# A change to a kernel

A Trainium2 kernel in raw Bass. Each change is traced through the code before it is run; then its result is given, and at the end why.

## The inputs

From the reference program:

~~~python
kernel_name = 'mk_gnn_resnorm_d2_gnn_r8_fd6dff'
_drawn_inputs = setup_inputs
def setup_inputs(seed: int=0):
    np.random.seed(seed)
    _w = jnp.asarray
    def _rec_inputs():
        import jax
        import jax.numpy as jnp
        _gk = jax.random.key(seed)
        x = -0.0009044 + 1 * jax.random.normal(jax.random.fold_in(_gk, 1), (12500, 16), jnp.float32)
        src = jax.random.randint(jax.random.fold_in(_gk, 2), (400000,), 0, 12500, jnp.int32)
        dst = jax.random.randint(jax.random.fold_in(_gk, 3), (400000,), 0, 12500, jnp.int32)
        _o = jnp.argsort(dst, stable=True)
        src = src[_o]
        dst = dst[_o]
        edge_attr_16 = 0.000189758 + 1.00013 * jax.random.normal(jax.random.fold_in(_gk, 11), (400000, 16), jnp.float32)
        edge_attr_2 = jax.random.uniform(jax.random.fold_in(_gk, 12), (400000, 2), jnp.float32, 0.0, 1)
        return (x, src, dst, edge_attr_16, edge_attr_2)
    x, src, dst, edge_attr_16, edge_attr_2 = _rec_inputs()
    def _L0_gnn_setup():
        import jax, jax.numpy as jnp
        import numpy as np
        N_NODES = 12500
        N_EDGES = 400000
        N_CH = 16
        DT_MIN, DT_MAX = (0.01, 2.0)
        EPS = 1e-06
        key = jax.random.key(seed)
        k1, k2, k3 = jax.random.split(key, 3)
        u = jax.random.normal(k1, (N_NODES, N_CH), dtype=jnp.float32)
        edge_index = jax.random.randint(k2, (2, N_EDGES), 0, N_NODES, dtype=jnp.int64)
        edge_attr = jax.random.uniform(k3, (N_EDGES, 2), dtype=jnp.float32)
        dt = jnp.full((1,), 0.2, dtype=jnp.float32)
        g = jnp.full((1,), 9.81, dtype=jnp.float32)
        return {'u': u, 'edge_index': edge_index, 'edge_attr': edge_attr, 'dt': dt, 'g': g}
    _L0_gnn_all = _L0_gnn_setup()
    _L0_gnn_in = {k: v for k, v in _L0_gnn_all.items() if k in ('dt', 'g')}
    del _L0_gnn_all
    def _L1_gnn_setup():
        import jax, jax.numpy as jnp
        import numpy as np
        N_NODES = 12500
        N_EDGES = 400000
        D_FEAT = 16
        key = jax.random.key(seed)
        k1, k2, k3 = jax.random.split(key, 3)
        x = jax.random.normal(k1, (N_NODES, D_FEAT), dtype=jnp.float32)
        edge_index = jax.random.randint(k2, (2, N_EDGES), 0, N_NODES, dtype=jnp.int64)
        edge_attr = jax.random.normal(k3, (N_EDGES, D_FEAT), dtype=jnp.float32)
        return {'x': x, 'edge_index': edge_index, 'edge_attr': edge_attr}
    _L1_gnn_all = _L1_gnn_setup()
    _L1_gnn_in = {k: v for k, v in _L1_gnn_all.items() if k in ()}
    del _L1_gnn_all
    return {'x': x, 'src': src, 'dst': dst, 'edge_attr_16': edge_attr_16, 'edge_attr_2': edge_attr_2, 'L0_gnn_dt': _L0_gnn_in['dt'], 'L0_gnn_g': _L0_gnn_in['g']}
def setup_inputs(seed=0):
    import zlib
    import numpy as np
    out = dict(_drawn_inputs(seed))
    spreads = {}
    factors = {}
    for name, (base, spread) in spreads.items():
        noise = np.random.default_rng([zlib.crc32(name.encode()), seed]).standard_normal(out[name].shape)
        drawn = base * np.exp(spread * noise) if base else spread * noise
        out[name] = jnp.asarray(drawn.astype(out[name].dtype))
    for name, factor in factors.items():
        out[name] = (out[name] * factor).astype(out[name].dtype)
    return out
~~~

## The kernel

This version passes the check below. Parts that the changes do not touch are left out, as marked.

~~~python
import concourse.bass as bass
from concourse import mybir
from contextlib import ExitStack
def gnn_kernel(nc, x, src, dst, edge_attr_16, edge_attr_2, dt_in, g_in, out):
    f32, bf16, f16, i32 = mybir.dt.float32, mybir.dt.bfloat16, mybir.dt.float16, mybir.dt.int32
    ALU = mybir.AluOpType
    ACT = mybir.ActivationFunctionType
    AX = mybir.AxisListType.X
    ds = bass.ds
    P = 128
    NODES, F = x.shape
    EDGES = src.shape[0]
    J = 25
    CH = P * J
    C = EDGES // CH
    assert C * CH == EDGES and C % 2 == 1 and C <= P and C >= 7
    LO = P // F
    HI = -(-NODES // LO)
    HB = -(-HI // 32) * 8
    HCOL = 4 * HB
    WIN = 112
    SPL = 3
    HLV = 2
    V = 2 * F + 2
    ONE = V - 1
    PADN = NODES + 140
    XR = 125
    XC = NODES // XR
    HT = -(-HI // P)
    FULLH = NODES // LO // P
    SIXTEENS = XR // 16 * 16
    RING, LEAD = 13, 12
    assert XR == C
    assert NODES <= 1 << 14 and WIN == 16 * 7
    EPS = 1e-5
    xparts_d = nc.dram_tensor("xparts_d", [PADN, SPL * F], bf16, kind="Internal").ap()
    rel_d = nc.dram_tensor("rel_d", [C, CH], f16, kind="Internal").ap()
# ... lines 38 to 42 left out
    with ctx:
        def sb(name, shape, dt):
            return ctx.enter_context(nc.sbuf_tensor(name, shape, dt))
        def pb(name, shape, dt):
            return ctx.enter_context(nc.psum_tensor(name, shape, dt))
        def sem(name):
            return ctx.enter_context(nc.semaphore(name))
# ... lines 50 to 60 left out
        more_rel = sb("more_rel", [P, J], f32)
# ... lines 62 to 69 left out
        SPREAD = J * HLV * LO * F
# ... lines 71 to 76 left out
        left = sb("left", [P, J, ONE], f32)
        pay = sb("pay", [P, J, F + 1], f32)
        parts = sb("parts", [P, J, SPL, V], bf16)
        halves = sb("halves", [P, J, HLV, F], f16)
# ... lines 81 to 97 left out
        before = sb("before", [P, P], f32)
# ... lines 99 to 112 left out
        PER = 10
        TPB = 512 * 4 // (P * 2)
# ... lines 115 to 119 left out
        CLEAR = (2 * XC * F, 2 * XC * F + CH)
# ... lines 121 to 137 left out
        dve_step = sem("dve_step")
# ... lines 139 to 181 left out
        more_b = sem("more_b")
        more_dhot = sem("more_dhot")
        more_sum = sem("more_sum")
        x_fin_clear = sem("x_fin_clear")
        x_fin_loaded = sem("x_fin_loaded")
        src_done = sem("src_done")
        src_in = [sem("src_in_act"), sem("src_in_dve")]
        centred = sem("centred")
        squared = sem("squared")
        fin_dst = sem("fin_dst")
        fin_count = sem("fin_count")
        attr_ready = sem("attr_ready")
        fin_ps = sem("fin_ps")
        fin_free = sem("fin_free")
        var_ready = sem("var_ready")
        std_ready = sem("std_ready")
        out_ready = sem("out_ready")
        out_done = sem("out_done")
        block = ctx.enter_context(nc.Block())
        PAIRS = (C - 3) // 2
        def bc(ap, axis, n):
            u = ap.unsqueeze(axis)
            shape = list(u.shape)
            shape[axis] = n
            return u.to_broadcast(shape)
        def later(base, g, first):
            return nc.s_assert_within(base + (g - first + 1) * WIN, 0, NODES - 1,
                                      skip_runtime_bounds_check_because="windows are counted up to the one that holds the greatest dst")
        def further_span(eng, c):
            return nc.values_load_multi_w_load_instructions(more_tab[0:1, ds(c, 2)], engines=[eng.engine], min_val=0, max_val=C * (NODES // WIN))[1]
        def further_in(eng, span, body):
            first, last = span
            with eng.If(last > first):
                with eng.Fori(first, last) as g:
                    body(g, first)
        HALF = LO // 2
        turned_src = ps_src[:, :, :].rearrange("p q (h m) -> p (q h) m", m=P)
        def fin_bank(h, half):
            return [ps_x[:, 0, :], ps_x[:, 1, :], ps_x[:, 2, :], ps_w][h % 2 * 2 + half]
        big = fin_mem
        NF = HT * P
        sum_f = big[:, 0:HT * LO * V].rearrange("p (h l v) -> p h l v", h=HT, l=LO)
        rest_v = hi_hot[:, :, :].rearrange("p r c -> p (r c)").bitcast(f32)
        src_t = rest_v[:, 0:HCOL]
        u_all = rest_v[:, HCOL:HCOL + NF].rearrange("p (h m) -> p h m", h=HT)
        tmp_all = rest_v[:, HCOL + NF:HCOL + 2 * NF].rearrange("p (h m) -> p h m", h=HT)
        attr = dst_hots[:, :].bitcast(f32)[:, 0:NF].rearrange("p (h m) -> p h m", h=HT)
        known = nodes_mem[:, :].bitcast(f32)[:, 0:NF].rearrange("p (h m) -> p h m", h=HT)
        stat = big[:, HT * LO * V:HT * LO * V + 5 * HT * LO]
        H2 = HT // 2
        def stats(q, i=None):
            lo, hi = {None: (0, HT), 0: (0, H2), 1: (H2, HT)}[i]
            return stat[:, q * HT * LO + lo * LO:q * HT * LO + hi * LO]
        assert H2 <= 8 and HT - H2 <= 8
        TURN_AT, PART_AT = 3, 7
        TAIL = NODES * F - FULLH * P * P
        TROW, TCOL = TAIL // P, TAIL % P
        SUM_AT, ROWS_AT = 11, 0
        FIVES = J // 5
        EARLY = 3
        LATE_AT = {2: 1, 3: 1, 8: 2}
        PIECES = {0: ["x_of_dst"], 1: ["x_in", "rel2"], 4: ["window"], 5: ["diff", "dst_hot"], 6: ["attr_left", "dst_hot"], 7: ["pay", "lo"],
                  8: ["dst_hot"], 9: ["scale", "dst_hot"], 10: ["scaled", "attr_parts"], 11: ["left", "dst_hot"], 12: ["parts"], 14: ["dst_rel"],
                  15: ["spread"], 16: ["spread"], 18: ["spread"], 19: ["spread"], 22: ["spread"], 23: ["spread"], 24: ["slope"]}
        FIRST_PIECES = {0: ["dst_rel", "slope"]}
        SECOND_PIECES = {0: ["attr_left", "rel2"] + ["dst_hot"] * 5 + ["attr_parts", "dst_rel", "x_of_dst", "x_in", "lo", "diff", "pay", "scale", "scaled", "left", "parts",
                            "slope"] + ["spread"] * 6}
        FIRST_HALF = ["dst_rel", "slope"]
        A_STEPS, B_STEPS, W_STEPS = 2, 19, 1
        NSTEP = A_STEPS + B_STEPS + W_STEPS
        HOTS_FREE, HOTS_READY = 5, 2
        def slot(j):
            return j % RING
        @block.sync
        def _(sp):
            def load_src(c, b):
                sp.dma_start(src_i[:, b, :], src_v[ds(c, 1), :, :].rearrange("o p j -> (o p) j")).then_inc(src_loaded[b], 16)
            def load_dst(c, b):
                sp.dma_start(dst_i[:, b, :], dst_v[ds(c, 1), :, :].rearrange("o p j -> (o p) j")).then_inc(dst_loaded[b], 16)
            def load_a2(c, b):
                sp.dma_start(a2[:, b, :], a2_v[ds(c, 1), :, :].rearrange("o p j -> (o p) j")).then_inc(a2_loaded[b], 16)
            def load_a16(c, b):
                sp.dma_start(a16[:, b, :], a16_v[ds(c, 1), :, :].rearrange("o p j -> (o p) j")).then_inc(a16_loaded[b], 16)
            def load_rel(c):
                sp.dma_start(rel_all[:, :, :].rearrange("p j e -> p (j e)"), rel_d[ds(c, 1), :].to_broadcast([P, CH])).then_inc(rel_loaded, 16)
            def load_window(c):
                base = sp.value_load(base_tab[0:1, ds(c, 1)], min_val=0, max_val=NODES - 1)
                sp.dma_start(xwin[0:WIN, :], xparts_d[ds(base, WIN), :]).then_inc(win_loaded, 16)
            load_src(0, 0)
            dst_rows = dst.rearrange("(c e) -> c e", e=CH)
            sp.dma_start(dst_all[0:SIXTEENS, :], dst_rows[0:SIXTEENS, :]).then_inc(dst_all_loaded, 16)
            sp.dma_start(dst_all[SIXTEENS:C, :], dst_rows[SIXTEENS:C, :]).then_inc(dst_all_loaded, 16)
            load_dst(0, 0)
            load_src(1, 1)
            load_a2(0, 0)
            load_a16(0, 0)
            load_dst(1, 1)
            load_a2(1, 1)
            load_a16(1, 1)
            sp.wait_ge(rel_ready, 1)
            sp.dma_start(rel_d[0:SIXTEENS, :], rel_split[0:SIXTEENS, :]).then_inc(rel_stored, 16)
            sp.dma_start(rel_d[SIXTEENS:C, :], rel_split[SIXTEENS:C, :]).then_inc(rel_stored, 16)
            sp.wait_ge(rel_stored, 32)
            load_rel(0)
            sp.wait_ge(xparts_stored, 64)
            sp.wait_ge(tables_ready, 1)
            load_window(0)
            def reload_src(n, b):
                sp.wait_ge(pay_ready if isinstance(n, int) and n == 0 else lo_ready, n + 1)
                load_src(n + 2, b)
            def reload_edges(m, b):
                sp.wait_ge(dst_rel_ready, m + 1)
                load_dst(m + 2, b)
                sp.wait_ge(x_dst_ready, m + 1)
                load_window(m + 1)
                sp.wait_ge(node_diff_ready, m + 2)
                sp.sem_inc(rel_begun, 1)
                load_rel(m + 2)
                sp.wait_ge(slope_ready, m + 1)
                load_a2(m + 2, b)
                sp.wait_ge(attr_left_ready, m + 1)
                load_a16(m + 2, b)
            sp.wait_ge(node_diff_ready, 1)
# ... lines 305 to 336 left out
        def _(pool):
# ... lines 338 to 341 left out
            def gather(k, b, pace=None, first=None):
                pool.wait_ge(src_loaded[b], k * 16 + 16)
                pool.sem_inc(gather_begun, 1)
                for j in range(J):
                    if pace is not None and j % GROUP == 0:
                        pool.wait_ge(hi_hot_free, pace + j)
                        pool.sem_inc(gather_begun, 1)
                    if first is not None and j % GROUP == 0 and first[j // GROUP] is not None:
                        pool.wait_ge(*first[j // GROUP])
                        pool.sem_inc(gather_begun, 1)
# ... lines 352 to 354 left out
            AHEAD, GROUP = 10, 5
# ... lines 356 to 366 left out
        def _(act):
# ... lines 368 to 386 left out
            def take_turned():
                for q in range(3):
                    nc.scalar.copy(further_node[0:WIN, q * TPB:(q + 1) * TPB, :], turned[0:WIN, q * TPB:(q + 1) * TPB, :])
                return nc.scalar.copy(further_node[0:WIN, J - 1, :], turned_last[0:WIN, :])
            def further_rows(n):
                base = act.value_load(base_tab[0:1, ds(n, 1)], min_val=0, max_val=NODES - 1)
                span = further_span(act, n)
                def more(g, first):
                    act.wait_ge(more_x, g + 1)
                    act.dma_start(xwin_more[0:WIN, :], xparts_d[ds(later(base, g, first), WIN), :]).then_inc(more_loaded, 16)
                    act.wait_ge(more_turned, g + 1)
                    take_turned().then_inc(more_evac, 1)
                further_in(act, span, more)
            def finish(n, k, b, first=False):
                further_rows(n)
                if not first:
                    attr_parts(n, k, b)
                if isinstance(n, int) and n == 0:
                    act.wait_ge(lo_ready, 1)
                    nc.scalar.copy(lo_rows[:, :, :, :], bc(lo_hot[:, :, :], 3, F)).then_inc(lo_rows_ready, 1)
                act.wait_ge(pay_ready, n + 1)
                nc.scalar.copy(parts[:, :, 0, 0:F + 1], pay[:, :, :]).then_inc(part0_ready, 1)
                act.wait_ge(scaled_ready, n + 1)
                if not (isinstance(n, int) and n == 0):
                    act.wait_ge(spread_ready, n * FIVES)
                nc.scalar.copy(halves[:, :, 0, :], scaled[:, :, :]).then_inc(half0_ready, 1)
                act.wait_ge(left_ready, n + 1)
                nc.scalar.copy(parts[:, :, 1, 0:F + 1], left[:, :, 0:F + 1]).then_inc(part1_ready, 1)
                if not (isinstance(n, int) and n == 0):
                    act.wait_ge(lo_ready, n + 1)
                    nc.scalar.copy(lo_rows[:, :, :, :], bc(lo_hot[:, :, :], 3, F)).then_inc(lo_rows_ready, 1)
            def attr_parts(m, k, b, first=False):
                act.wait_ge(a16_loaded[b], k * 16 + 16)
                if not first:
                    act.wait_ge(window_done, m)
                nc.scalar.copy(parts[:, :, 0, F + 1:2 * F + 1], a16[:, b, :].rearrange("p (j f) -> p j f", f=F)).then_inc(attr0_ready, 1)
                act.wait_ge(attr_left_ready, m + 1)
                nc.scalar.copy(parts[:, :, 1, F + 1:2 * F + 1], left[:, :, F + 1:2 * F + 1]).then_inc(attr1_ready, 1)
            def node_hot(m, b):
                act.wait_ge(rel_loaded, m * 16 + 16)
                if not (isinstance(m, int) and m == 0):
                    act.wait_ge(x_dst_ready, m)
                nc.scalar.activation(node_of_dst[:, :, :], rel_all[:, :, :], ACT.Abs, bias=row_neg[:, 0:1], scale=1.0).then_inc(node_diff_ready, 1)
                act.wait_ge(node_diff_ready, m + 1)
                nc.scalar.activation(node_of_dst[:, :, :], node_of_dst[:, :, :], ACT.Relu, bias=ones[:, 0:1], scale=-1.0).then_inc(node_hot_ready, 1)
# ... lines 432 to 454 left out
            def half(t, i):
                return t[:, 0:H2, :] if i == 0 else t[:, H2:HT, :]
# ... lines 457 to 464 left out
        def _(pe):
# ... lines 466 to 472 left out
            def turn(hots):
                for j in range(J):
                    last = nc.tensor.transpose(turned[0:WIN, j, :] if j < 3 * TPB else turned_last[0:WIN, :], hots[:, j, :], ident_b[:, :])
                return last
            def take_row(nodes, window, j):
                return nc.tensor.matmul(ps_x[:, j // PER, (j % PER) * SPL * F:(j % PER + 1) * SPL * F],
                                        nodes[0:WIN, j, :], window, start=True, stop=True)
            def take_rows(nodes, window):
                for j in range(J):
                    last = take_row(nodes, window, j)
                return last
            def take_sum(hots, j):
                return nc.tensor.matmul(ps_w[0:SPL * V, 0:WIN], parts[:, j, :, :].rearrange("p k v -> p (k v)"),
                                        hots[:, j, :], start=(j == 0), stop=(j == J - 1))
            def sums(hots):
                for j in range(J):
                    last = take_sum(hots, j)
                return last
            def x_of_dst(m):
                pe.wait_ge(win_loaded, m * 16 + 16)
                pe.wait_ge(node_hot_ready, m + 1)
                take_rows(node_of_dst, xwin[0:WIN, :]).then_inc(x_dst_ready, 1)
            def further_rows(n):
                span = further_span(pe, n)
                def more(g, first):
                    pe.wait_ge(more_hot, g + 1)
                    turn(more_node).then_inc(more_turned, 1)
                    pe.wait_ge(more_loaded, g * 16 + 16)
                    pe.wait_ge(more_evac, g + 1)
                    take_rows(further_node, xwin_more[0:WIN, :]).then_inc(more_x, 1)
                further_in(pe, span, more)
                return span
            def window_sums(n, span, first=False):
                pe.wait_ge(dst_hot_ready, n + 1)
                pe.wait_ge(parts_ready, n + 1)
                if not first:
                    pe.wait_ge(win_added, n)
                sums(dst_of_node).then_inc(win_sum_ready, 1)
                further_sums(span)
            def further_sums(span):
                def more(g, first):
                    pe.wait_ge(more_dhot, g + 1)
                    sums(more_node).then_inc(more_sum, 1)
                further_in(pe, span, more)
            def first_matmul(out_bank, weights, moving, stop):
                return nc.tensor.matmul(out_bank, weights, moving, start=False, stop=stop)
            def matmul_again(out_bank, weights, moving, stop):
                return nc.tensor.add_instruction(mybir.InstMatmult(
                    name=nc.get_next_instruction_name(), engine=pe.engine, start_tensor_calc=False, stop_tensor_calc=stop,
                    tile_size=(P, P), tile_position=(0, 0), ldweights=False,
                    ins=[pe.lower_ap(moving), pe.lower_ap(weights)], outs=[pe.lower_ap(out_bank)]))
            def tile(c, j, stop, does_sums, does_rows):
                if j % HOTS_READY == 0:
                    pe.wait_ge(hi_hot_ready, c * J + j + min(HOTS_READY, J - j))
                for k in range(HLV):
                    weights = spread[:, j, k, :, :].rearrange("p l f -> p (l f)")
                    for q in range(4):
                        last = (matmul_again if q else first_matmul)(ps_src[:, q, 0:HB], weights, hi_hot[:, slot(j), q * HB:(q + 1) * HB],
                                                                     stop and k == HLV - 1)
                    if k == HLV - 1:
                        last.then_inc(hi_hot_free, 1)
                    first, count = (0, 1) if k == 0 else (1, 2)
                    for s in range((j - SUM_AT) * 3 + first, (j - SUM_AT) * 3 + first + count):
                        if does_sums and 0 <= s < J:
                            one = take_sum(dst_of_node, s)
                            if s == J - 1:
                                one.then_inc(win_sum_ready, 1)
                    r = (j - ROWS_AT) * 2 + k
                    if does_rows and 0 <= r < J:
                        one = take_row(node_of_dst, xwin[0:WIN, :], r)
                        if r == J - 1:
                            one.then_inc(x_dst_ready, 1)
            def turn_sums(h):
                n = min(P, HCOL - h * P)
                if h == 0:
                    pe.wait_ge(win_added, C)
                if h >= 2:
                    pe.wait_ge(fin_free, h - 1)
                for l in range(LO):
                    last = nc.tensor.transpose(fin_bank(h, l // HALF)[0:n, (l % HALF) * SPL * V:(l % HALF + 1) * SPL * V],
                                               dst_sum[0:SPL * V, h * P * LO + l:h * P * LO + l + (n - 1) * LO + 1:LO],
                                               ident[0:SPL * V, 0:SPL * V])
                last.then_inc(fin_dst, 1)
            def stage(c, finish, begin):
                if finish:
                    span = further_rows(c + 1)
                for j in range(J):
                    if j % 5 == 0:
                        pe.wait_ge(spread_ready, c * FIVES + (j // 5 + 1))
                    if j == SUM_AT and finish:
                        pe.wait_ge(dst_hot_ready, c + 2)
                        pe.wait_ge(parts_ready, c + 2)
                        pe.wait_ge(win_added, c + 1)
                    if j == ROWS_AT and begin:
                        pe.wait_ge(win_loaded, c * 16 + 48)
                        pe.wait_ge(node_hot_ready, c + 3)
                        pe.wait_ge(x_dst_added, c + 2)
                    tile(c, j, not finish and j == J - 1, finish, begin)
                    if j == SUM_AT + (J - 1) // 3 and finish:
                        further_sums(span)
                    if not finish and 0 <= j - TURN_AT < HT:
                        turn_sums(j - TURN_AT)
            pe.wait_ge(tables_ready, 1)
            x_of_dst(0)
            span = further_rows(0)
            pe.wait_ge(x_dst_added, 1)
            x_of_dst(1)
            window_sums(0, span, first=True)
            with pe.Fori(0, C - 2) as i:
# ... lines 582 to 593 left out
        def _(dve):
            v = nc.vector
            count = [0]
            def step(ins):
                count[0] += 1
                ins.then_inc(dve_step, 1)
            def settle(base=0):
                dve.wait_ge(dve_step, base + count[0])
            v.memset(zeros[:, :], 0.0).then_inc(zeros_ready, 1)
            step(v.memset(ones[:, :], 1.0))
# ... lines 604 to 614 left out
            v.tensor_scalar(row_neg[:, :], row_i[:, :], -1.0, None, ALU.mult).then_inc(row_neg_ready, 1)
            settle()
            step(v.memset(lim[:, 3:4], EPS))
            step(v.memset(parts[:, :, 0, ONE:ONE + 1], 1.0))
            step(v.tensor_scalar(ident[:, :], col_f[:, :], row_f[:, 0:1], None, ALU.is_equal))
            step(v.tensor_scalar(ident_b[:, :], col_f[:, :], row_f[:, 0:1], None, ALU.is_equal))
            step(v.tensor_scalar(before[:, :], col_f[:, :], row_f[:, 0:1], None, ALU.is_gt))
            settle()
            xr = x_rows.rearrange("p (n f) -> p n f", f=F)
            dve.wait_ge(x_loaded, 32)
            dve.wait_ge(xpart0_ready, 1)
            v.tensor_tensor(x_rest, xr, x_split[:, :, 0, :], ALU.subtract).then_inc(xrest_ready, 1)
            dve.wait_ge(dst_all_loaded, 32)
            step(v.tensor_reduce(lim[0:C, 0:1], dst_all, AX, ALU.min))
            dve.wait_ge(xrest_ready, 1)
            dve.wait_ge(xpart1_ready, 1)
            v.tensor_tensor(x_split[:, :, 2, :], x_rest, x_split[:, :, 1, :], ALU.subtract).then_inc(xparts_ready, 1)
            settle()
            v.tensor_scalar(rel_split.rearrange("c (j p) -> c j p", p=P), dst_all.rearrange("c (p j) -> c j p", j=J),
                            lim[0:C, 0:1], None, ALU.subtract).then_inc(rel_ready, 1)
            v.tensor_reduce(lim[0:C, 1:2], dst_all, AX, ALU.max).then_inc(dst_max_ready, 1)
            dve.wait_ge(dst_max_ready, 1)
            step(v.tensor_tensor(more_i[0:C, 0:1], lim[0:C, 1:2], lim[0:C, 0:1], ALU.subtract))
            step(v.tensor_scalar(base_diag[0:C, 0:C], ident[0:C, 0:C], lim[0:C, 0:1], None, ALU.mult))
            settle()
            step(v.tensor_single_scalar(more_i[0:C, 1:2], more_i[0:C, 0:1], 4, ALU.arith_shift_right))
            settle()
            step(v.tensor_single_scalar(more_i[0:C, 0:1], more_i[0:C, 1:2], 9363, ALU.mult))
            settle()
            step(v.tensor_single_scalar(more_i[0:C, 1:2], more_i[0:C, 0:1], 16, ALU.arith_shift_right))
            settle()
            v.tensor_copy(more_f[0:C, :], more_i[0:C, 1:2]).then_inc(tab_sum, 1)
            dve.wait_ge(tab_sum, 2)
            step(v.tensor_copy(base_tab[0:1, 0:C], ps_w[0:1, 0:C]))
            step(v.tensor_copy(more_tab[0:1, 0:C + 1], ps_w[0:1, P:P + C + 1]))
            settle()
            v.tensor_copy(base_all[:, 0:C], ps_w[:, 2 * P:2 * P + C]).then_inc(tables_ready, 1)
            dve.wait_ge(tables_ready, 1)
            by_stage = stage_tab[:, :].rearrange("o (s q) -> o q s", q=4)
            step(v.tensor_copy(by_stage[:, 0, 1:C + 1], more_tab[0:1, 0:C]))
            step(v.tensor_copy(by_stage[:, 1, 0:C + 1], more_tab[0:1, 0:C + 1]))
            step(v.tensor_copy(by_stage[:, 2, 0:C], more_tab[0:1, 1:C + 1]))
            step(v.tensor_copy(by_stage[:, 3, 1:C + 1], base_tab[0:1, 0:C]))
            settle()
            start = count[0]
            def x_dst_add(out_t):
                for q in range(3):
                    n = min(PER, J - q * PER)
                    yield v.tensor_reduce(out_t[:, q * PER:q * PER + n, :],
                                          ps_x[:, q, 0:n * SPL * F].rearrange("p (j k f) -> p j f k", k=SPL, f=F), AX, ALU.add)
            done = {}
            def load_stage(s):
                before_last, last, after, base = nc.values_load_multi_w_load_instructions(
                    stage_tab[0:1, ds(s * 4, 4)], engines=[dve.engine], min_val=0, max_val=max(C * (NODES // WIN), NODES - 1))[1]
                done["window"] = (before_last, last)
                done["span"] = (last, after)
                done["base"] = base
            def finish(n, k, b, piece, base_step):
                def settle_here(mark=None):
                    dve.wait_ge(dve_step, base_step + (count[0] if mark is None else done[mark]))
                if piece == "x_of_dst":
                    load_stage(n)
                    span = done["span"]
                    dve.wait_ge(x_dst_ready, n + 1)
                    dve.wait_ge(dst_rel_ready, n + 1)
                    for ins in x_dst_add(x_dst):
                        step(ins)
                    step(v.tensor_scalar(more_rel[:, :], dst_rel[:, b, :], 0.0, None, ALU.add))
                    done["x"] = count[0]
                    def more(g, first):
                        settle_here()
                        dve.wait_ge(more_a, g * 5 + 1)
                        v.tensor_scalar(more_rel[:, :], more_rel[:, :], float(-WIN), None, ALU.add).then_inc(more_a, 1)
                        dve.wait_ge(more_a, g * 5 + 2)
                        v.tensor_tensor(more_node[:, :, :], bc(more_rel[:, :], 2, WIN), bc(col_f[:, 0:WIN], 1, J), ALU.is_equal).then_inc(more_hot, 1)
                        dve.wait_ge(more_x, g + 2)
                        for ins in x_dst_add(x_dst_more):
                            ins.then_inc(more_a, 1)
                        dve.wait_ge(more_a, g * 5 + 5)
                        v.tensor_tensor(x_dst[:, :, :], x_dst[:, :, :], x_dst_more[:, :, :], ALU.add).then_inc(more_a, 1)
                    further_in(dve, span, more)
                if piece == "attr_parts":
                    dve.wait_ge(attr_left_ready, n + 1)
                    dve.wait_ge(attr1_ready, n + 1)
                    v.tensor_tensor(parts[:, :, 2, F + 1:2 * F + 1], left[:, :, F + 1:2 * F + 1], parts[:, :, 1, F + 1:2 * F + 1], ALU.subtract)
                if piece == "lo":
                    if isinstance(n, int) and n == 0:
                        dve.wait_ge(src_loaded[0], 16)
                    step(v.tensor_single_scalar(lo_i[:, :], src_i[:, b, :], LO - 1, ALU.bitwise_and))
                    step(v.tensor_single_scalar(hi_i[:, :], src_i[:, b, :], LO.bit_length() - 1, ALU.logical_shift_right))
                    settle_here()
                    step(v.tensor_copy(hi_f[:, b, :], hi_i[:, :]))
                    v.tensor_tensor(lo_hot[:, :, :], bc(lo_i[:, :], 2, LO), bc(col_i[:, 0:LO], 1, J), ALU.is_equal).then_inc(lo_ready, 1)
                if piece == "x_in":
                    settle_here("x")
                    dve.wait_ge(more_a, done["span"][1] * 5 + 1)
                    dve.sem_inc(x_dst_added, 1)
                if piece == "diff":
                    dve.wait_ge(gathered[b], (k + 1) * 16 * J)
                    xs = x_src[:, b, :].rearrange("p (j f) -> p j f", f=F)
                    step(v.tensor_tensor(x_dst[:, :, :], x_dst[:, :, :], xs, ALU.subtract))
                if piece == "pay":
                    settle_here()
                    v.tensor_tensor(pay[:, :, 0:F], x_dst[:, :, :], bc(w[:, :], 2, F), ALU.mult).then_inc(pay_ready, 1)
                if piece == "scale":
                    dve.wait_ge(pay_ready, n + 1)
                    step(v.tensor_reduce(top[:, :], pay[:, :, 0:F], AX, ALU.max, apply_absolute_value=True))
                    settle_here()
                    step(v.tensor_single_scalar(top[:, :].bitcast(i32), top[:, :].bitcast(i32), 0x7F800000, ALU.bitwise_and))
                    settle_here()
                    step(v.tensor_scalar(top[:, :].bitcast(i32), top[:, :].bitcast(i32), float(15 << 23), None, ALU.max))
                    settle_here()
                    step(v.tensor_scalar(unscale[:, :].bitcast(i32), top[:, :].bitcast(i32), -1.0, float(268 << 23), ALU.mult, ALU.add))
                    done["unscale"] = count[0]
                    step(v.tensor_scalar(scale[:, b, :].bitcast(i32), top[:, :].bitcast(i32), float(-(14 << 23)), None, ALU.add))
                if piece == "scaled":
                    settle_here("unscale")
                    v.tensor_tensor(scaled[:, :, :], pay[:, :, 0:F], bc(unscale[:, :], 2, F), ALU.mult).then_inc(scaled_ready, 1)
                if piece == "left":
                    dve.wait_ge(part0_ready, n + 1)
                    v.tensor_tensor(left[:, :, 0:F + 1], pay[:, :, :], parts[:, :, 0, 0:F + 1], ALU.subtract).then_inc(left_ready, 1)
                if piece == "parts":
                    dve.wait_ge(scaled_ready, n + 1)
                    dve.wait_ge(half0_ready, n + 1)
                    step(v.tensor_tensor(halves[:, :, 1, :], scaled[:, :, :], halves[:, :, 0, :], ALU.subtract))
                    done["half1"] = count[0]
                    dve.wait_ge(left_ready, n + 1)
                    dve.wait_ge(part1_ready, n + 1)
                    v.tensor_tensor(parts[:, :, 2, 0:F + 1], left[:, :, 0:F + 1], parts[:, :, 1, 0:F + 1], ALU.subtract).then_inc(parts_ready, 1)
                if piece == "rel2":
                    dve.wait_ge(dst_rel_ready, n + 1)
                    step(v.tensor_copy(dst_rel2[:, :, :], bc(dst_rel[:, b, :], 2, 2)))
                    done["rel2"] = count[0]
                if piece == "dst_hot":
                    at = done.setdefault(piece, 0)
                    done[piece] += 1
                    five = slice(at * 5, at * 5 + 5)
                    if at == 0:
                        settle_here("rel2")
                        if not (isinstance(n, int) and n == 0):
                            dve.wait_ge(win_sum_ready, n)
                    ins = v.tensor_tensor(dst_of_node[:, five, :].rearrange("p j (n t) -> p j n t", t=2),
# ... lines 757 to 760 left out
                    else:
                        step(ins)
                if piece == "spread":
                    at = done.setdefault(piece, 0)
                    done[piece] += 1
                    if at == 0:
                        settle_here("half1")
                        dve.wait_ge(lo_rows_ready, n + 1)
                    spread_half(n, at // 2, at % 2)
                if piece == "attr_left":
                    attr_left(n, b)
            def attr_left(m, b):
                dve.wait_ge(attr0_ready, m + 1)
                v.tensor_tensor(left[:, :, F + 1:2 * F + 1], a16[:, b, :].rearrange("p (j f) -> p j f", f=F),
                                parts[:, :, 0, F + 1:2 * F + 1], ALU.subtract).then_inc(attr_left_ready, 1)
            def add_window(n, b, base_step):
                span = done["window"]
                base = nc.s_assert_within(done["base"], 0, NODES - 1,
                                          skip_runtime_bounds_check_because="it is the least dst of a chunk")
                dve.wait_ge(win_sum_ready, n + 1)
                if not (isinstance(n, int) and n == 0):
                    dve.wait_ge(win_added, n)
                win = dst_sum[0:SPL * V, ds(base, WIN)]
                v.tensor_tensor(win, win, ps_w[0:SPL * V, 0:WIN], ALU.add).then_inc(win_added, 1)
                step(v.tensor_scalar(more_rel[:, :], dst_rel[:, b, :], 0.0, None, ALU.add))
                def more(g, first):
                    dve.wait_ge(dve_step, base_step + count[0])
                    dve.wait_ge(win_added, n + 1)
                    dve.wait_ge(more_b, g * 2 + 1)
                    v.tensor_scalar(more_rel[:, :], more_rel[:, :], float(-WIN), None, ALU.add).then_inc(more_b, 1)
                    dve.wait_ge(more_b, g * 2 + 2)
                    v.tensor_tensor(more_node[:, :, :], bc(more_rel[:, :], 2, WIN), bc(col_f[:, 0:WIN], 1, J), ALU.is_equal).then_inc(more_dhot, 1)
                    dve.wait_ge(more_sum, g + 1)
                    wn = dst_sum[0:SPL * V, ds(later(base, g, first), WIN)]
                    v.tensor_tensor(wn, wn, ps_w[0:SPL * V, 0:WIN], ALU.add).then_inc(more_b, 1)
                further_in(dve, span, more)
                dve.wait_ge(more_b, span[1] * 2 + 1)
                dve.sem_inc(window_done, 1)
            def spread_half(n, five, q):
                if q == 0 and isinstance(n, int) and n == 0:
                    dve.wait_ge(xparts_stored, 64)
                elif q == 0:
                    dve.wait_ge(hi_hot_free, n * J + (five * 5 + 5 + LEAD - J))
                tiles = slice(five * 5, five * 5 + 5)
                ins = v.tensor_tensor(spread[:, tiles, q, :, :], lo_rows[:, tiles, :, :], bc(halves[:, tiles, q, :], 2, LO), ALU.mult)
                if q == HLV - 1:
                    ins.then_inc(spread_ready, 1)
            def begin(m, k, b, piece, base_step):
                if piece == "dst_rel":
                    dve.wait_ge(dst_loaded[b], k * 16 + 16)
                    v.tensor_scalar(dst_rel[:, b, :], dst_i[:, b, :], base_all[:, ds(m, 1)], None, ALU.subtract).then_inc(dst_rel_ready, 1)
                if piece == "slope":
                    dve.wait_ge(a2_loaded[b], k * 16 + 16)
                    step(v.tensor_scalar(dx[:, :], a2[:, b, 0:2 * J:2], 1e-6, None, ALU.max))
                    dve.wait_ge(dve_step, base_step + count[0])
                    step(v.reciprocal(w[:, :], dx[:, :]))
                    dve.wait_ge(dve_step, base_step + count[0])
                    v.tensor_tensor(pay[:, :, F], a2[:, b, 1:2 * J:2], w[:, :], ALU.mult).then_inc(slope_ready, 1)
            def one_hot(c, b, j):
                if j % HOTS_FREE == 0:
                    dve.wait_ge(hi_hot_free, c * J + j + min(HOTS_FREE, J - j))
                v.tensor_scalar(hi_hot[:, slot(j), :], col_h[:, :], hi_f[:, b, j:j + 1], scale[:, b, j:j + 1],
                                ALU.is_equal, ALU.mult).then_inc(hi_hot_ready, 1)
            def late(c, j):
                for _ in range(LATE_AT.get(j, 0)):
                    at = done.setdefault("late", 0)
                    done["late"] += 1
                    spread_half(c, EARLY + at // 2, at % 2)
            def steps_before(c):
                return start + A_STEPS + (A_STEPS + B_STEPS) + c * NSTEP
            def stage(c, b, k_next, k_later, tiles, does_begin, base_step, pieces=PIECES):
                count[0] = 0
                done.clear()
                dve.wait_ge(dve_step, base_step)
                for j in range(J):
                    if tiles:
                        one_hot(c, b, j)
                        late(c, j)
                    for piece in pieces.get(j, []):
                        if piece in FIRST_HALF:
                            if does_begin:
                                begin(c + 2, k_later, b, piece, base_step)
                        elif piece == "window":
                            add_window(c, b, base_step)
                        else:
                            finish(c + 1, k_next, 1 - b, piece, base_step)
            stage(-2, 0, 0, 0, False, True, start, FIRST_PIECES)
            dve.wait_ge(sums_clear, 3)
            stage(-1, 1, 0, 0, False, True, start + A_STEPS, SECOND_PIECES)
            with dve.Fori(0, PAIRS) as i:
                stage(i * 2, 0, i, i + 1, True, True, steps_before(i * 2))
                assert count[0] == NSTEP, count
                stage(i * 2 + 1, 1, i + 1, i + 1, True, True, steps_before(i * 2 + 1))
            stage(C - 3, 0, PAIRS, PAIRS + 1, True, True, steps_before(C - 3))
            stage(C - 2, 1, PAIRS + 1, 0, True, False, steps_before(C - 2))
            fin = [0]
            fin_base = steps_before(C - 1) - A_STEPS
            def fstep(ins):
                fin[0] += 1
                ins.then_inc(dve_step, 1)
            def fsettle():
                dve.wait_ge(dve_step, fin_base + fin[0])
            def op(ins):
                fstep(ins)
                fsettle()
            def part_sums(h):
                n = min(P, HCOL - h * P)
                dve.wait_ge(fin_dst, h + 1)
                for half in range(2):
                    last_add = v.tensor_reduce(sum_f[0:n, h, half * HALF:(half + 1) * HALF, :],
                                               fin_bank(h, half)[0:n, 0:HALF * SPL * V].rearrange("p (l k v) -> p l v k", k=SPL, v=V),
                                               AX, ALU.add)
                    fstep(last_add) if half == 0 else last_add.then_inc(fin_free, 1)
            dve.wait_ge(dve_step, fin_base)
            done.clear()
            count[0] = 0
            for j in range(J):
                one_hot(C - 1, 0, j)
                late(C - 1, j)
                if j == 0:
                    load_stage(C)
                    add_window(C - 1, 0, fin_base)
                    fin[0] = count[0]
                    dve.wait_ge(hi_hot_free, (C - 1) * J + LEAD)
                    fstep(v.memset(sum_f[:, HT - 1, :, :], 0.0))
                if j == PART_AT:
                    fsettle()
                if 0 <= j - PART_AT < HT:
                    part_sums(j - PART_AT)
            G = HT * LO
            nodes = lambda t: t.rearrange("p h (l f) -> p (h l) f", f=F)
            sums = sum_f.rearrange("p h l v -> p (h l) v")
            def blocks(t, i):
                return nodes(t if i is None else t[:, 0:H2, :] if i == 0 else t[:, H2:HT, :])
            cnt, mean = stats(2), stats(3)
            k3, x3 = nodes(known), nodes(x_fin)
            fsettle()
            dve.wait_ge(fin_free, HT)
            dve.wait_ge(x_fin_loaded, 16 * (4 + (TCOL > 0)))
            op(v.tensor_scalar(cnt, sums[:, :, ONE], 1.0, None, ALU.max))
            v.reciprocal(cnt, cnt).then_inc(fin_count, 1)
            op(v.tensor_scalar(gdt[:, 2:3], gdt[:, 0:1], 0.01, 2.0, ALU.max, ALU.min))
            op(v.tensor_scalar(gdt[:, 3:4], gdt[:, 2:3], -1.0, None, ALU.mult))
            op(v.tensor_scalar(mean, sums[:, :, F], gdt[:, 1:2], None, ALU.mult))
            op(v.tensor_tensor(k3, sums[:, :, 0:F], x3, ALU.mult))
            op(v.tensor_tensor(k3, k3, bc(mean, 2, F), ALU.add))
            op(v.scalar_tensor_tensor(k3, k3, gdt[:, 3:4], x3, ALU.mult, ALU.add))
            op(v.tensor_tensor(k3, x3, k3, ALU.add))
            dve.wait_ge(src_done, 1)
            dve.wait_ge(hi_hot_free, C * J + LEAD)
            for q in (1, 3):
                v.tensor_copy(src_t[:, q * HB:(q + 1) * HB], ps_src[:, q, 0:HB]).then_inc(src_in[1], 1)
            for i in range(2):
                dve.wait_ge(fin_ps, H2 if i == 0 else HT)
                got = turned_src[:, 0:H2, :] if i == 0 else turned_src[:, 8:8 + HT - H2, :]
                op(v.scalar_tensor_tensor(blocks(tmp_all, i), nodes(got), gdt[:, 2:3], blocks(x_fin, i), ALU.mult, ALU.mult))
                op(v.tensor_tensor(blocks(u_all, i), blocks(known, i), blocks(tmp_all, i), ALU.add))
            for n in range(2):
                if n:
                    dve.wait_ge(attr_ready, 1)
                    for i in range(2):
                        op(v.tensor_tensor(blocks(u_all, i), blocks(u_all, i), blocks(attr, i), ALU.add))
                for i in range(2):
                    op(v.tensor_reduce(stats(3, i), blocks(u_all, i), AX, ALU.add))
                    op(v.tensor_scalar(stats(3, i), stats(3, i), 1.0 / F, None, ALU.mult))
                    v.tensor_tensor(blocks(u_all, i), blocks(u_all, i), bc(stats(3, i), 2, F), ALU.subtract).then_inc(centred, 1)
                for i in range(2):
                    dve.wait_ge(squared, n * 2 + i + 1)
                    v.tensor_reduce(stats(0, i), blocks(tmp_all, i), AX, ALU.add).then_inc(var_ready, 1)
                for i in range(2):
                    dve.wait_ge(std_ready, n * 2 + i + 1)
                    op(v.reciprocal(stats(4, i), stats(1, i)))
                    ins = v.tensor_tensor(blocks(u_all, i), blocks(u_all, i), bc(stats(4, i), 2, F), ALU.mult)
                    op(ins) if n == 0 else ins.then_inc(out_ready, 1)
_INS = ['x', 'src', 'dst', 'edge_attr_16', 'edge_attr_2', 'L0_gnn_dt', 'L0_gnn_g']
def kernel(**inputs):
    import numpy as _np
    import concourse.bacc as _bacc
    from concourse import mybir as _mybir
    from concourse.bass_utils import run_bass_kernel_spmd as _run
    nc = _bacc.Bacc("TRN2", target_bir_lowering=False, num_devices=1)
    arrays, args = {}, []
    for name in _INS:
        a = _np.ascontiguousarray(inputs[name])
        arrays[f"in_{name}_dram"] = a
        args.append(nc.dram_tensor(f"in_{name}_dram", a.shape, _mybir.dt.from_np(a.dtype), kind="ExternalInput").ap())
    out = nc.dram_tensor("out_0_dram", inputs['x'].shape, _mybir.dt.float32, kind="ExternalOutput").ap()
# ... lines 948 to 951 left out
~~~

## The check

Each version is built for the chip and then run in the instruction-level simulator with its race detector on. The run must end, and the outputs must be finite and agree with the reference within bounds. A version can fail by a data race, a semaphore race, a deadlock, NaN or inf, wrong values, a read of memory that it has not written, or a refusal by the build. The simulator fills memory that was never written with NaN and refuses most reads of bytes that still belong to an earlier tile.

## Change 1, to the kernel above

~~~diff
--- before.py
+++ after.py
@@ -240,7 +240,7 @@
         FIVES = J // 5
         EARLY = 3
         LATE_AT = {2: 1, 3: 1, 8: 2}
-        PIECES = {0: ["x_of_dst"], 1: ["x_in", "rel2"], 4: ["window"], 5: ["diff", "dst_hot"], 6: ["attr_left", "dst_hot"], 7: ["pay", "lo"],
+        PIECES = {2: ["x_of_dst"], 3: ["x_in", "rel2"], 4: ["dst_hot"], 5: ["diff"], 6: ["attr_left", "dst_hot"], 7: ["pay", "lo"],
                   8: ["dst_hot"], 9: ["scale", "dst_hot"], 10: ["scaled", "attr_parts"], 11: ["left", "dst_hot"], 12: ["parts"], 14: ["dst_rel"],
                   15: ["spread"], 16: ["spread"], 18: ["spread"], 19: ["spread"], 22: ["spread"], 23: ["spread"], 24: ["slope"]}
         FIRST_PIECES = {0: ["dst_rel", "slope"]}
@@ -673,7 +673,8 @@
                 def settle_here(mark=None):
                     dve.wait_ge(dve_step, base_step + (count[0] if mark is None else done[mark]))
                 if piece == "x_of_dst":
-                    load_stage(n)
+                    if isinstance(n, int) and n == 0:
+                        load_stage(n)
                     span = done["span"]
                     dve.wait_ge(x_dst_ready, n + 1)
                     dve.wait_ge(dst_rel_ready, n + 1)
@@ -832,6 +833,9 @@
                 count[0] = 0
                 done.clear()
                 dve.wait_ge(dve_step, base_step)
+                if tiles:
+                    load_stage(c + 1)
+                    add_window(c, b, base_step)
                 for j in range(J):
                     if tiles:
                         one_hot(c, b, j)
@@ -840,8 +844,6 @@
                         if piece in FIRST_HALF:
                             if does_begin:
                                 begin(c + 2, k_later, b, piece, base_step)
-                        elif piece == "window":
-                            add_window(c, b, base_step)
                         else:
                             finish(c + 1, k_next, 1 - b, piece, base_step)
             stage(-2, 0, 0, 0, False, True, start, FIRST_PIECES)
@@ -874,13 +876,13 @@
             dve.wait_ge(dve_step, fin_base)
             done.clear()
             count[0] = 0
+            load_stage(C)
+            add_window(C - 1, 0, fin_base)
+            fin[0] = count[0]
             for j in range(J):
                 one_hot(C - 1, 0, j)
                 late(C - 1, j)
                 if j == 0:
-                    load_stage(C)
-                    add_window(C - 1, 0, fin_base)
-                    fin[0] = count[0]
                     dve.wait_ge(hi_hot_free, (C - 1) * J + LEAD)
                     fstep(v.memset(sum_f[:, HT - 1, :, :], 0.0))
                 if j == PART_AT:
~~~

### Trace

1. The hunks in order.
- `PIECES`: "window" goes from j=4; "x_of_dst" moves 0→2; "x_in" and "rel2" move 1→3; the first "dst_hot" moves 5→4; "diff" stays at 5.
- `finish`/"x_of_dst": `load_stage(n)` runs only for the Python integer 0. It touches `done["span"]` and registers read from `stage_tab`.
- `stage`: with tiles, `load_stage(c + 1)` and `add_window(c, b, base_step)` run before tile 0. This touches `ps_w`, `dst_sum`, `more_rel`, `more_node`, `win_added`, `more_b`, `window_done` and one `dve_step`.
- `stage` loop: the "window" branch is removed.
- Tail: `load_stage(C)`, `add_window(C - 1, 0, fin_base)` and `fin[0] = count[0]` move ahead of the tile loop.

2. Does each user of `done` still find its values? `done.clear()` comes first, then `load_stage(c + 1)`. The table gives q0 at s = more_tab[s-1], q1 = more_tab[s], q2 = more_tab[s+1], q3 = base_tab[s-1]. For c=10, s=11: the window pair and base belong to chunk 10, and the span belongs to chunk 11. `finish(c + 1, ...)` is chunk 11. Stage -1 has no tiles, but there n = -1+1 = 0 is an integer, so `load_stage(0)` runs. Stage -2 has only "dst_rel" and "slope". In the loop c is `i * 2`, n is no integer, and the early load serves. Stages C-3=122 and C-2=123 have tiles. No missing key.

3. Step counts. Each stage still issues 22 counted steps, so `assert count[0] == NSTEP` can hold. The window's `step` is now count 1; `x_dst_add` gives 2, 3, 4; `more_rel` gives 5; `done["x"]` = 5. `settle_here("x")` at j=3 waits for base+5. "rel2" is then marked at j=3 and the first "dst_hot" reads that mark at j=4. There are five "dst_hot" entries: 4, 6, 8, 9, 11. In the tail `fin[0]` becomes 1 before the memset's `fstep`, as formerly. These agree.

4. Does waiting for the window before tile 0 lock DVE and PE? `dve.wait_ge(win_sum_ready, n + 1)` for chunk c is met in PE stage c-1. There s = (19-11)*3 = 24 at j=19, k=0 carries the increment. PE needs hots of c-1 up to tile 19, `spread_ready`, `dst_hot_ready` c+1 and `parts_ready` c+1. DVE issued all of these in stage c-1 or earlier: hots at each j, late spreads by j=8, "parts" at 12. For c=0 the sums come from `window_sums(0, span, first=True)`, fed by stage -1. For the tail, PE stage 123 makes sums of chunk 124. No edge leads back to DVE stage c.

5. Does the later "x_of_dst"/"x_in" lock? PE at tile 0 of stage c waits `x_dst_added` c+2, now given at DVE j=3. Until then DVE waits in `one_hot` at j=0 for c*25+5. With LEAD 12 that is 18 tiles of c-1. In `late` at j=2 it waits c*25+20+12-25, which is 20 tiles of c-1. PE frees tile 19 before `further_sums`. The j=5 hot needs 23 tiles of c-1, also short of stage c. `x_dst_ready` c+2 was raised in PE stage c-1 at r=24, j=12. Closed by `last.then_inc(hi_hot_free, 1)` in tile 19.

6. Extra windows. PE orders `further_sums` of chunk c in stage c-1 before `further_rows(c + 1)` in stage c. DVE now meets `add_window(c)` first and "x_of_dst" second, which is the same order. For the drawn graph 3200 sorted edges span about 100 nodes against WIN=112, so these bodies mostly do not run.

7. Shared memory of the window. PE rewrites `ps_w` at j=11 only after `pe.wait_ge(win_added, c + 1)`. ACT overwrites the `parts` attribute columns after `window_done`, now raised sooner but still after the sums. `dst_rel[:, b, :]` is rewritten by "dst_rel" at j=14, after the read. `dst_of_node` is rewritten from j=4, behind `win_sum_ready`. All ordered.

8. `more_rel` has two writers, and their order is swapped. In the window: `step(v.tensor_scalar(more_rel[:, :], dst_rel[:, b, :], 0.0, None, ALU.add))`. In "x_of_dst": the same full [128, 25] tile from `dst_rel[:, 1 - b]`, in effect. Before the change, the x_of_dst write at j=0 was followed by "x_in" at j=1, whose `settle_here("x")` waited for that step; the window write at j=4 came after. The stage head `dve.wait_ge(dve_step, base_step)` ordered the other direction. Now the window write (count 1) comes first. Is any wait for base+1 met before the second write?

9. Waits between them: `more_b` (already satisfied with an empty span), `hi_hot_free` at j=0 and at late j=2, `x_dst_ready` and `dst_rel_ready`. The `hi_hot_free` values come from PE tiles of c-1, fed by hots issued before the window. `x_dst_ready` c+2 and `dst_rel_ready` c+2 come from stage c-1. `settle_here()` in "x_of_dst" stands inside `more`, so it does not run with an empty span, and it follows the second write anyway. `settle_here("x")` at j=3 is too late. So no semaphore orders the two writes; only DVE program order does, with three hots, a spread and three reductions between.

10. Does program order suffice? The Trainium skill's Vector engine page says the pipeline drain does not make a same-engine read after write safe without a semaphore, and that one intervening op removed the staleness in measurements; ScalarE and VectorE queues are described as strict FIFO. It does not say how a write after write is treated, nor does any printed line say how the detector judges it. The passing code gives one hint. `fstep(v.memset(sum_f[:, HT - 1, :, :], 0.0))` is followed by `fsettle()` at `PART_AT`, ahead of a DVE reduction that overwrites part of that tile. That guards the same kind of pair. Against it, `attr_parts` carries no increment and PE relies on the later `parts_ready`, so completion in order on DVE is accepted.

11. Would values suffer? On the chip the window value of `more_rel` is unused when the span is empty, and the later write wins in queue order. Finite, right values follow. Only the detector can object.

12. New operands: none; `later`, `ds(base, WIN)` and the tables are the same. Left-out lines in `finish`, `gather` and the SP loop are not judged.

13. Weighing: no deadlock, no wrong count and no stale table was found. The one fault is the unwaited pair of `more_rel` writes in every stage from 0 on, which turns on whether same-engine writes must be ordered by a semaphore. The explicit `fsettle()` before an overwrite leans slightly to a reported race; a pass remains nearly as likely.

Verdict before the run: it fails with a data race (chance of passing: 46 in 100).

### Result

The version failed with a data race.

~~~text
RaceCondition: Single-core race (core 0)
WRITE(more_rel) without proper synchronization with prior op WRITE(more_rel) which is DVE instruction #79, but this WRITE is only synchronized with DVE instructions through #70.
Prior Instruction I-3122 : DVE TensorScalarPtr out=[dt.float32@more_rel_set:[[25, 128], [1, 25]]] in=[dt.float32@dst_rel_set:[[50, 128], [1, 25]], 0] op0=AluOpType.add reverse0=False op1=AluOpType.bypass reverse1=False apply_transpose=False is_tensor_scalar_addr=False is_scalar_tensor_tensor=False is_tensor_tensor_scan=False negate_second_output=False  update:S[dve_step]++1
Current Instruction I-3189 : DVE TensorScalarPtr out=[dt.float32@more_rel_set:[[25, 128], [1, 25]]] in=[dt.float32@dst_rel_set+25:[[50, 128], [1, 25]], 0] op0=AluOpType.add reverse0=False op1=AluOpType.bypass reverse1=False apply_transpose=False is_tensor_scalar_addr=False is_scalar_tensor_tensor=False is_tensor_tensor_scan=False negate_second_output=False  update:S[dve_step]++1
~~~

## Trying a fix

Steps 8 and 9 found it. I-3122, DVE instruction #79, is the window's copy into `more_rel`; I-3189 is the `x_of_dst` copy from `dst_rel_set+25`. DVE had waited only through #70, so `x_of_dst` must first wait for the window's `dve_step`.

~~~diff
--- before.py
+++ after.py
@@ -679,4 +679,5 @@
                     dve.wait_ge(x_dst_ready, n + 1)
                     dve.wait_ge(dst_rel_ready, n + 1)
+                    settle_here()
                     for ins in x_dst_add(x_dst):
                         step(ins)
~~~

In a stage with tiles, `settle_here()` now waits for `base_step + 1`, the window's own increment, before `more_rel` is written again. In stage -1 it waits for steps already issued, so it cannot lock, and no step count changes. The opposite order stays covered by the stage head, and the tail has no `x_of_dst`. Extra windows already end in `more_b` and `more_a` waits. A second hidden race at a moved piece is the remaining risk, and looks small. Chance of passing: 87 in 100.

The patched version passed the check.

The run confirms the cause and the moved window on the drawn inputs; the patched version was not run on a chip. The patch cures the reported race: DVE now waits for the window's `dve_step` before the second write. It also orders more than that pair: the reductions into `x_dst` wait for that step too, and in stage -1 the call also waits for earlier steps although no early window precedes it.

## Why change 1 failed

The deciding rule comes from the message: to the detector, program order on DVE does not order two writes of the same bytes; a wait that covers the first of them, or an explicit drain, must. Before the change, `settle_here("x")` in "x_in" supplied that wait between the two writers.

On a chip harm is unlikely (not run): the queue is strict FIFO, several DVE ops intervene, and with an empty span the first value is dead.

The trace in hindsight. Steps 8 and 9 decided it, and their finding holds. One count in step 3 is too wide: 22 steps hold for stages 0 to C-3 only, while stage -2 issues 2, stage -1 issues 21 and stage C-2 issues 20, which `steps_before` and `fin_base` allow for. Step 10 left open how the checker judges same-engine write after write, and step 13 leaned on the `fsettle()` before the overwrite of `sum_f`; the message settles that it demands a wait or an explicit drain even with hots, a spread and three reductions between. Nothing in the finding rested on left-out lines.

To carry over. When a change swaps two writers of one scratch tile on the Vector engine, look for the wait that stood between them in the old order and check that a wait that covers the now earlier write, or an explicit drain, stands between them in the new order, including when a runtime loop runs no trip.
